# Deepening the expert pipeline of a linear-attention and mixture-of-experts kernel from three stages to four, with a new assignment of PSUM banks

A Trainium2 kernel in raw Bass, reviewed for correctness before it was run.

## The reference

~~~python
import numpy as np
import jax
import jax.numpy as jnp
def _softmax(x, axis=-1):
    return jax.nn.softmax(x, axis=axis)
def _gelu(x):
    return jax.nn.gelu(x, approximate=True)
def _silu(x):
    return jax.nn.silu(x)
def _sigmoid(x):
    return jax.nn.sigmoid(x)
def _layernorm(x, axis=-1, eps=1e-05):
    m = jnp.mean(x, axis=axis, keepdims=True)
    v = jnp.var(x, axis=axis, keepdims=True)
    return (x - m) / jnp.sqrt(v + eps)
def _scatter_add(tgt, idx, src, axis=0):
    return tgt.at[idx].add(src)
def _segment_sum(src, seg, n):
    return jax.ops.segment_sum(src, seg, n)
kernel_name = 'mk_seq_preln_d1_jaxref_r8_30cbd6'
def setup_inputs(seed: int=0):
    np.random.seed(seed)
    _w = jnp.asarray
    def _L0_attn_setup():
        import jax, jax.numpy as jnp
        import numpy as np
        DIM = 128
        B, N = (8, 512)
        EPS = 1e-06
        key = jax.random.key(seed)
        k1, k2, k3, k4 = jax.random.split(key, 4)
        x = jax.random.normal(k1, (B, N, DIM), dtype=jnp.float32)
        s = 1.0 / np.sqrt(DIM)
        W_qkv = jax.random.uniform(k2, (3 * DIM, DIM), jnp.float32, -s, s)
        W_out = jax.random.uniform(k3, (DIM, DIM), jnp.float32, -s, s)
        b_out = jax.random.uniform(k4, (DIM,), jnp.float32, -s, s)
        return {'x': x, 'W_qkv': W_qkv, 'W_out': W_out, 'b_out': b_out}
    _L0_attn_in = _L0_attn_setup()
    def _L0_ffn_setup():
        import math
        import jax, jax.numpy as jnp
        from jax import lax
        import numpy as np
        E = 16
        K = 2
        CF = 1.25
        key = jax.random.key(seed)
        k0, k1, k2, k3, k4 = jax.random.split(key, 5)
        B, S, D, H = (2, 256, 128, 128)
        scale = 0.02
        return {'x': jax.random.normal(k0, (B, S, D), dtype=jnp.float32), 'router_w': jax.random.normal(k1, (D, E), dtype=jnp.float32) * scale, 'gate_w': jax.random.normal(k2, (E, D, H), dtype=jnp.float32) * scale, 'up_w': jax.random.normal(k3, (E, D, H), dtype=jnp.float32) * scale, 'down_w': jax.random.normal(k4, (E, H, D), dtype=jnp.float32) * scale}
    _L0_ffn_in = _L0_ffn_setup()
    _d = {'L0_attn_x': _L0_attn_in['x'], 'L0_attn_W_qkv': _L0_attn_in['W_qkv'], 'L0_attn_W_out': _L0_attn_in['W_out'], 'L0_attn_b_out': _L0_attn_in['b_out'], 'L0_ffn_router_w': _L0_ffn_in['router_w'], 'L0_ffn_gate_w': _L0_ffn_in['gate_w'], 'L0_ffn_up_w': _L0_ffn_in['up_w'], 'L0_ffn_down_w': _L0_ffn_in['down_w']}
    _x0 = _d['L0_attn_x']
    _d['L0_attn_x'] = jax.random.normal(jax.random.fold_in(jax.random.key(seed), 1), (16, 256, 128), dtype=_x0.dtype)
    del _x0
    return _d
def reference(L0_attn_x, L0_attn_W_qkv, L0_attn_W_out, L0_attn_b_out, L0_ffn_router_w, L0_ffn_gate_w, L0_ffn_up_w, L0_ffn_down_w):
    def _L0_attn_ref(x, W_qkv, W_out, b_out):
        import jax, jax.numpy as jnp
        import numpy as np
        DIM = 128
        B, N = (8, 512)
        EPS = 1e-06
        qkv = jnp.einsum('bnd,ed->bne', x, W_qkv)
        q, k, v = jnp.split(qkv, 3, axis=-1)
        q = jax.nn.relu(q) + EPS
        k = jax.nn.relu(k) + EPS
        kv = jnp.einsum('bnd,bne->bde', k, v)
        z = 1.0 / (jnp.einsum('bnd,bd->bn', q, k.sum(axis=1)) + EPS)
        attn = jnp.einsum('bnd,bde,bn->bne', q, kv, z)
        return jnp.einsum('bne,fe->bnf', attn, W_out) + b_out
    def _L0_ffn_ref(x, router_w, gate_w, up_w, down_w):
        import math
        import jax, jax.numpy as jnp
        from jax import lax
        import numpy as np
        E = 16
        K = 2
        CF = 1.25
        B, S, D = x.shape
        xf = x.reshape(-1, D)
        T = B * S
        capacity = max(1, math.ceil(T * K / E * CF))
        Cbuf = K * capacity
        logits = xf @ router_w
        probs = jax.nn.softmax(logits, axis=-1)
        w, idx = lax.top_k(probs, K)
        oh = jax.nn.one_hot(idx, E, dtype=w.dtype)
        rank = jnp.cumsum(oh, axis=0) - oh
        myrank = jnp.sum(rank * oh, axis=-1)
        keep = myrank < capacity
        w = jnp.where(keep, w, 0.0)
        flat_e = idx.reshape(-1)
        flat_w = w.reshape(-1)
        keep_f = keep.reshape(-1)
        tok = jnp.repeat(jnp.arange(T, dtype=jnp.int32), K)
        ohk = jax.nn.one_hot(flat_e, E, dtype=jnp.int32) * keep_f[:, None].astype(jnp.int32)
        pos = jnp.cumsum(ohk, axis=0) - ohk
        slot = jnp.sum(pos * ohk, axis=-1)
        e_idx = jnp.where(keep_f, flat_e, E)
        dispatch = jnp.full((E + 1, Cbuf), T, dtype=jnp.int32).at[e_idx, slot].set(tok)
        wbuf = jnp.zeros((E + 1, Cbuf), dtype=w.dtype).at[e_idx, slot].set(flat_w)
        dispatch = dispatch[:E]
        wbuf = wbuf[:E]
        x_pad = jnp.concatenate([xf, jnp.zeros((1, D), xf.dtype)], axis=0)
        xe = x_pad[dispatch]
        gate = jnp.einsum('ecd,edh->ech', xe, gate_w)
        up = jnp.einsum('ecd,edh->ech', xe, up_w)
        hidden = jax.nn.silu(gate) * up
        out = jnp.einsum('ech,ehd->ecd', hidden, down_w)
        out = out * wbuf[:, :, None]
        combined = jnp.zeros((T + 1, D), dtype=xf.dtype).at[dispatch.reshape(-1)].add(out.reshape(-1, D))
        return combined[:T].reshape(B, S, D)
    x = L0_attn_x
    x = x + _L0_attn_ref(_layernorm(x, axis=-1), L0_attn_W_qkv, L0_attn_W_out, L0_attn_b_out)
    x = x + _L0_ffn_ref(_layernorm(x, axis=-1), L0_ffn_router_w, L0_ffn_gate_w, L0_ffn_up_w, L0_ffn_down_w)
    return x
_drawn_inputs = setup_inputs
def setup_inputs(seed=0):
    import zlib
    import numpy as np
    out = dict(_drawn_inputs(seed))
    spreads = {}
    factors = {'L0_ffn_router_w': 8.0, 'L0_ffn_gate_w': 8.0, 'L0_ffn_up_w': 8.0, 'L0_ffn_down_w': 8.0}
    for name, (base, spread) in spreads.items():
        noise = np.random.default_rng([zlib.crc32(name.encode()), seed]).standard_normal(out[name].shape)
        drawn = base * np.exp(spread * noise) if base else spread * noise
        out[name] = jnp.asarray(drawn.astype(out[name].dtype))
    for name, factor in factors.items():
        out[name] = (out[name] * factor).astype(out[name].dtype)
    return out
~~~

## The kernel before

This version passed the check below.

Parts that the change does not touch are left out, as marked.

~~~python
import concourse.bass as bass
from concourse import mybir
from concourse.alu_op_type import AluOpType as ALU
from contextlib import ExitStack
BLK = 128
def sizes(tokens, experts, choices):
    cap = -(-tokens * choices * 5 // (experts * 4))
    pitch = 2 * tokens
    rows = experts * pitch + BLK
    return cap, pitch, rows
def linear_attention_moe(nc, x, w_qkv, w_out, b_out, router_w, gate_w, up_w, down_w,
                         xbuf, y2, out):
    F32, BF16 = mybir.dt.float32, mybir.dt.bfloat16
    I32, U32 = mybir.dt.int32, mybir.dt.uint32
    ACT = mybir.ActivationFunctionType
    AX = mybir.AxisListType.X
    P = 128
    NB, N, D = x.shape
    TB = N // P
    NT = NB * TB
    E = router_w.shape[1]
    K = 2
    NTOK = NB * N
    CAP, PITCH, _ = sizes(NTOK, E, K)
    SPARE = E * PITCH
    LEV = NTOK // BLK
    W = D + 2
    FIRST, TOKEN = D, D + 1
    R = 4
    XNR = 8
    DE = D + E
    VC = D + 2 * E
    ATT_EPS, LN_EPS = 1e-6, 1e-5
    WAKE = 10
    EARLY = 10
    U = 8
    PAIRS = U // 2
    FIRSTS = E // U
    STATIC = K * NTOK // BLK // U
    MINTURNS = STATIC + 1
    MAXN = K * NTOK // BLK + E
    NFULL = -(-(K * NTOK - E * (BLK - 1)) // BLK)
    TAILTURN = FIRSTS + (NFULL - E) // U
    NL = LEV * E
    XR, YR, WR = 8, 16, 8
    HALF = NT // 2
    CHUNKS = (0, 1, 4, 10, 16)
    GROUPS = (0, 1, 4, 7, 10, 13, 16)
    with ExitStack() as ctx:
        def sb(name, shape, dt=F32):
            return ctx.enter_context(nc.sbuf_tensor(name, shape, dt))
        def sem(name):
            return ctx.enter_context(nc.semaphore(name))
        banks = [ctx.enter_context(nc.psum_tensor(f"bank{i}", [P, 512], F32)) for i in range(8)]
# ... lines 55 to 83 left out
        tailrows = sb("tailrows", [P, W])
        xs = sb("xs", [P, NT, DE])
        xa = sb("xa", [P, NT, DE])
        xf = sb("xf", [P, NT, W])
        slots = sb("slots", [P, NT * K], U32)
        oh = sb("oh", [P, NT, K, E], BF16)
        seen = sb("seen", [P, NT + 1, K, E], BF16)
        top8 = sb("top8", [P, NT, 8])
        ez = sb("ez", [P, NT, E + K])
        esum = sb("esum", [P, NT])
        rsum = sb("rsum", [P, NT])
        wraw = sb("wraw", [P, NT, K])
        under = sb("under", [P, HALF, K, E])
        kept = sb("kept", [P, NT, K])
        wts = sb("wts", [P, NT, K])
        st1 = sb("st1", [P, NT, 6])
        mv1 = sb("mv1", [P, NT, 2])
        lv1 = sb("lv1", [P, NT])
        rs1 = sb("rs1", [P, NT])
        sd1 = sb("sd1", [P, NT])
        nb1 = sb("nb1", [P, NT])
        st2 = sb("st2", [P, R, TB, 6])
        mv2 = sb("mv2", [P, R, TB, 2])
        lv2 = sb("lv2", [P, R, TB])
        rs2 = sb("rs2", [P, NT])
# ... lines 109 to 130 left out
        rowp = sb("rowp", [P, 1])
        blocks = sb("blocks", [P, 1])
        turns_i = sb("turns_i", [P, 1], I32)
        row_i = sb("row_i", [1, P], I32)
        last = sb("last", [P, 1])
        last_i = sb("last_i", [1, NB], I32)
        eblk_i = sb("eblk_i", [P, P], I32)
        eblk = sb("eblk", [P, P])
        xe = sb("xe", [P, XR, W])
        ew = sb("ew", [P, WR, 3 * D])
        xeT = sb("xeT", [P, 2, 2 * P])
        sg = sb("sg", [P, 2, 2 * P])
        hT = sb("hT", [P, 2, 2 * P])
        ye = sb("ye", [P, YR, D])
        dst = sb("dst", [P, YR], U32)
        yg = sb("yg", [P, NT, K, D])
        d_w, d_bias, d_ew = sem("d_w"), sem("d_bias"), sem("d_ew")
        d_x = [sem(f"d_x{i}") for i in range(4)]
        c_pool, c_dve, c_tail = sem("c_pool"), sem("c_dve"), sem("c_tail")
        c_w, c_wc = sem("c_w"), sem("c_wc")
        names = ("st1 ag1 ln1 rs1 sd1 nb1 xb xn T cT K V Q k v lx q M ms O den zz x1 st2 ag2 ln2 rs2 nb2 xf mx ix oh tag "
                 "s1 s2 rank sel slots").split()
        S = {n: sem("a_" + n) for n in names}
        d_sc_early, d_sc = sem("d_sc_early"), sem("d_sc")
        t_names = ("early_ps done firstrow firsts cnt_ps tail full left levels whole active starts cum blocks turns rowv match rowp rows_ps rows eblk tables "
                   "batch_ps in_batch last_in last last_ps lasts z zs ez esum rsum wraw rank_ps under kept wts").split()
        T = {n: sem("t_" + n) for n in t_names}
        d_tail, d_tails = sem("d_tail"), sem("d_tails")
        d_xe = [sem(f"d_xe{i}") for i in range(XR)]
        d_ye = [sem(f"d_ye{i}") for i in range(YR)]
        B = {n: sem("b_" + n) for n in "xeT_ps xeT ew dst gu_ps sg hT y_ps ye".split()}
# ... lines 162 to 165 left out
        d_out = sem("d_out")
        def need(eng, s, n):
            if n > 0:
                eng.wait_ge(s, n)
# ... lines 170 to 172 left out
        out_t = out.rearrange("b (t p) d -> p (b t) d", p=P)
        def at(stage, q):
            if 0 <= q < NB:
                stage(q)
        STEPS = range(0, NB + 2)
# ... lines 178 to 182 left out
        def table_of(eng, tab, i, last):
            at = tab[0:1, U * i:U * i + U] if isinstance(i, int) else tab[0:1, bass.ds(U * i, U)]
            return nc.values_load_multi_w_load_instructions(
                at, engines=[eng.engine], min_val=0, max_val=last,
                skip_runtime_bounds_check_because="DVE makes the table from the experts' numbers and PITCH")[1]
        def later(i):
            return i - FIRSTS
        def turns_of(eng):
            eng.wait_ge(T["tables"], 1)
            return eng.value_load(turns_i[0:1, 0:1], min_val=0, max_val=FIRSTS - (-MAXN // U) - MINTURNS) + MINTURNS
        def pairs_to(eng, i, p):
            return 4 * i + p if isinstance(i, int) else eng.snap(4 * i + p)
        def slot_of(i, u, ring):
            return (U * i + u) % ring if isinstance(i, int) else u
        def landed(eng, i, u, ring, more=0):
            if isinstance(i, int):
                return 16 * ((U * i + u) // ring + more)
            return eng.snap(16 * i + 16 * (STATIC * U // ring - STATIC + more))
        def held(eng, i):
            if not isinstance(i, int):
                eng.sem_inc(b_held, 1)
        def in_turns(eng, step):
            for m in range(PAIRS * STATIC + 2):
                step([(divmod(m - k, PAIRS) if 0 <= m - k < PAIRS * STATIC else None) for k in range(3)])
            with eng.Fori(STATIC, turns_of(eng)) as i:
                for m in range(PAIRS + 2):
                    step([((i, m - k) if 0 <= m - k < PAIRS else None) for k in range(3)])
        def add_choice(k, j, signal):
            nc.vector.scalar_tensor_tensor(out=xa[:, j, 0:D], in0=yg[:, j, k, :], scalar=wts[:, j, k:k + 1], in1=xa[:, j, 0:D],
                                           op0=ALU.mult, op1=ALU.add).then_inc(signal, 1)
        @block.sync
        def _(sp):
            for c in range(4):
                some = slice(TB * CHUNKS[c], TB * CHUNKS[c + 1])
                sp.dma_start(xs[:, some, 0:D], x_t[:, some, :]).then_inc(d_x[c], 16)
                if c == 0:
                    sp.dma_start(bias_bc[:, 0:D], b_out.rearrange("(a d) -> a d", a=1).to_broadcast([P, D])).then_inc(d_bias, 16)
            sp.dma_start(ew_sb[:, 0:E, 0:D], gate_w.rearrange("e d h -> d e h")).then_inc(d_ew, 16)
            sp.dma_start(ew_sb[:, 0:E, D:2 * D], up_w.rearrange("e d h -> d e h")).then_inc(d_ew, 16)
# ... lines 222 to 224 left out
            def load_turn(i, rows):
                for u in range(U):
                    if u % 2 == 0 and (not isinstance(i, int) or i > 0):
                        sp.wait_ge(B["xeT_ps"], pairs_to(sp, i, u // 2 + 1 - PAIRS))
                        held(sp, i)
                        sp.wait_ge(B["dst"], pairs_to(sp, i, u // 2 + 1 - PAIRS))
                        held(sp, i)
                    v = slot_of(i, u, XR)
                    sp.dma_start(xe[:, v, :], xbuf[bass.ds(rows[u], BLK), :]).then_inc(d_xe[v], 16)
            def empty_tails(part):
                some = E // (TAILTURN - FIRSTS)
# ... lines 236 to 261 left out
        def _(pool):
            nc.gpsimd.memset(zeros[:, :], 0.0).then_inc(c_pool, 1)
            nc.gpsimd.memset(ident[:, :], 0.0).then_inc(c_pool, 1)
            nc.gpsimd.memset(tri_f[:, :], 1.0).then_inc(c_pool, 1)
            nc.gpsimd.memset(tailrows[:, :], 0.0).then_inc(c_pool, 1)
# ... lines 267 to 283 left out
            def scatter_rows(g):
# ... lines 285 to 287 left out
                for c in range(TB * K):
                    t, col = TB * g + c // K, (TB * g) * K + c
                    nc.gpsimd.indirect_dma_start(
                        out=xbuf, out_offset=bass.IndirectOffsetOnAxis(ap=slots[:, col:col + 1], axis=0),
                        in_=xf[:, t, :], in_offset=None,
                        bounds_check=last_row, oob_is_err=False).then_inc(d_sc_early if g < EARLY else d_sc, 16)
            for g in range(NB):
                scatter_rows(g)
            def scatter_turn(i):
                for u in range(U):
                    v = slot_of(i, u, YR)
                    if u % 2 == 0:
                        pool.wait_ge(B["ye"], pairs_to(pool, i, u // 2 + 1))
                        held(pool, i)
                    nc.gpsimd.indirect_dma_start(
# ... lines 303 to 311 left out
        def _(act):
# ... lines 313 to 325 left out
            def cast(name, src, q, dst_ap, psum):
                act.wait_ge(S[src], q + 1)
                nc.scalar.activation(dst_ap, psum, ACT.Copy).then_inc(S[name], 1)
            def xn_of(q):
                act.wait_ge(S["nb1"], group_of(q) + 1)
# ... lines 331 to 364 left out
            LOGS = {(0, "cT"): 1, (1, "rs2"): 2, (5, "v"): 3, (6, "ln2"): 4, (7, "ln2"): 5}
            AHEAD = {(0, "lx"): 1, (0, "ms"): 2, (2, "lx"): 3, (2, "xf"): 4, (3, "rs2"): 5, (5, "cT"): 6, (6, "cT"): 7, (7, "xf"): 8,
# ... lines 367 to 377 left out
            act.wait_ge(c_w, 1)
            nc.scalar.activation(wall[:, D + 2 * D + E:], banks[6][:, 0:E], ACT.Copy).then_inc(c_wc, 1)
            nc.scalar.activation(woT[:, 0:D], banks[7][:, 2 * D:3 * D], ACT.Copy).then_inc(c_wc, 1)
            nc.scalar.activation(wall[:, 0:2 * D], banks[7][:, 0:2 * D], ACT.Copy).then_inc(c_wc, 1)
            act.wait_ge(c_w, 2)
            nc.scalar.activation(woT[:, D:], banks[6][:, E:2 * E], ACT.Copy).then_inc(c_wc, 1)
            nc.scalar.activation(bias_bc[:, D:], banks[6][:, 2 * E:3 * E], ACT.Copy).then_inc(c_wc, 1)
            xnT_copy(0)
            act.wait_ge(c_w, 3)
            nc.scalar.activation(wall[:, 2 * D:2 * D + DE], banks[5][:, 0:DE], ACT.Copy).then_inc(c_wc, 1)
            for s in STEPS:
                at(v_copy, s - 1)
# ... lines 390 to 398 left out
                in_between(s, "rs2")
                at(m_copy, s - 1)
                in_between(s, "ms")
                at(xf_of, s - 2)
                in_between(s, "xf")
                if s == NB:
                    exponentials(0)
            exponentials(1)
            nc.scalar.activation(warm[:, :], ln_eps[:, :], ACT.Silu)
            def xeT_copy(i, p):
                act.wait_ge(B["xeT_ps"], pairs_to(act, i, p + 1))
                held(act, i)
                nc.scalar.activation(xeT[:, p % 2, :], banks[p % 2][:, 0:2 * P], ACT.Copy).then_inc(B["xeT"], 1)
            def silu(i, p):
                act.wait_ge(B["gu_ps"], pairs_to(act, i, p + 1))
                held(act, i)
                nc.scalar.activation(sg[:, p % 2, :], banks[2 + p % 2][:, 0:2 * P], ACT.Silu).then_inc(B["sg"], 1)
            def y_copy(i, p):
                v = slot_of(i, 2 * p, YR)
                for u in (0, 1):
                    n = landed(act, i, 2 * p + u, YR)
                    if not isinstance(i, int) or n > 0:
                        act.wait_ge(d_ye[v + u], n)
                        held(act, i)
                act.wait_ge(B["y_ps"], pairs_to(act, i, p + 1))
                held(act, i)
                nc.scalar.activation(ye[:, v:v + 2, :], banks[4 + p % 2][:, 0:2 * D].rearrange("p (b d) -> p b d", b=2),
                                     ACT.Copy).then_inc(B["ye"], 1)
            def step(now):
                for stage, pair in zip((xeT_copy, silu, y_copy), now):
                    if pair is not None:
                        stage(*pair)
            in_turns(act, step)
            for g in range(NB):
                act.wait_ge(f_out, TB * (g + 1))
                act.dma_start(out_t[:, tiles(g), :], xa[:, tiles(g), 0:D]).then_inc(d_out, 16)
            act.wait_ge(d_out, 16 * NB)
        @block.vector
        def _(dve):
            nc.vector.memset(ln_eps[:, :], LN_EPS).then_inc(c_dve, 1)
            nc.vector.memset(ones_bf[:, :], 1.0).then_inc(c_dve, 1)
            nc.vector.memset(vsb[:, :, :, 0], 1.0).then_inc(c_dve, 1)
# ... lines 441 to 449 left out
            nc.vector.tensor_copy(place1[:, :], part_i[:, :]).then_inc(c_dve, 1)
            nc.vector.tensor_scalar(step_f[:, :], step_i[:, :], float(BLK - 1), None, ALU.add).then_inc(c_dve, 1)
            nc.vector.tensor_copy(rowc[:, 0:NL], rowc_i[:, :]).then_inc(c_dve, 1)
            nc.vector.tensor_scalar(center[:, :], ident[:, :], -1.0 / D, None, ALU.add).then_inc(c_dve, 1)
            dve.wait_ge(c_dve, 15)
            nc.vector.tensor_tensor(pick[:, :, :], iota_e[:, 0:NB].unsqueeze(1).to_broadcast([P, NB, NB]),
# ... lines 456 to 466 left out
            def first_offsets(c):
                some = slice(TB * GROUPS[c], TB * GROUPS[c + 1])
                dve.wait_ge(S["rs1"], c + 1)
                nc.vector.scalar_tensor_tensor(out=nb1[:, some], in0=mv1[:, some, 0], scalar=-1.0, in1=rs1[:, some],
                                               op0=ALU.mult, op1=ALU.mult).then_inc(S["nb1"], 1)
            def add_bias(q):
                if q == 0:
# ... lines 474 to 488 left out
            def den_of(q):
                dve.wait_ge(S["O"], q + 1)
                nc.vector.tensor_scalar(den[:, q % R, :], attention_sums(q)[:, :, 0], ATT_EPS, None, ALU.add).then_inc(S["den"], 1)
            def zz_of(q):
                dve.wait_ge(S["den"], q + 1)
# ... lines 494 to 512 left out
            def nb2_of(q):
                dve.wait_ge(S["rs2"], q + 1)
                nc.vector.scalar_tensor_tensor(out=nb2[:, q % R, :], in0=mv2[:, q % R, :, 0], scalar=-1.0, in1=rs2[:, tiles(q)],
                                               op0=ALU.mult, op1=ALU.mult).then_inc(S["nb2"], 1)
            def top_of(q):
                dve.wait_ge(S["x1"], q + 1)
# ... lines 519 to 541 left out
            def sel_of(q):
                dve.wait_ge(S["rank"], q + 1)
                rows = banks[7][:, 0:TB * E].rearrange("p (t e) -> p t e", t=TB)
                nc.vector.tensor_tensor(sel[:, q % R, :, :, :], rows.unsqueeze(2).to_broadcast([P, TB, K, E]), oh[:, tiles(q), :, :],
                                        ALU.mult).then_inc(S["sel"], 1)
            def slots_of(q):
                dve.wait_ge(S["sel"], q + 1)
# ... lines 549 to 551 left out
            def early_blocks():
                dve.wait_ge(T["early_ps"], 1)
                nc.vector.tensor_scalar(done[:, :], banks[6][:, 0:E], float(BLK), None, ALU.is_ge).then_inc(T["done"], 1)
                dve.wait_ge(T["done"], 1)
                nc.vector.tensor_tensor(firstrow[:, :], done[:, :], rowc[:, 0:E], ALU.mult).then_inc(T["firstrow"], 1)
                dve.wait_ge(T["firstrow"], 1)
                nc.vector.tensor_scalar(firstrow_i[:, :], firstrow[0:1, :], float(SPARE), None, ALU.add).then_inc(T["firsts"], 1)
            def differences(part):
                t = halves[part]
# ... lines 561 to 565 left out
                nc.vector.tensor_tensor(ez[:, t, :], ez[:, t, :], rs2[:, t].unsqueeze(2).to_broadcast([P, n, E + K]),
                                        ALU.mult).then_inc(T["zs"], 1)
            STATS = {(0, "den"): (1, 2), (0, "x1"): (3,), (0, "s1"): (4,), (1, "den"): (5,), (1, "x1"): (6,), (1, "st2"): (7,), (1, "ix"): (8,),
                     (3, "den"): (9,), (3, "s1"): (10,), (4, "den"): (11,), (4, "slots"): (12,), (6, "den"): (13,), (6, "s1"): (14,),
                     (7, "x1"): (15,)}
            OFFSETS = {(0, "q"): 1, (1, "xb"): 2, (5, "ix"): 3, (8, "ix"): 4, (8, "sel"): 5}
# ... lines 572 to 612 left out
            nc.vector.tensor_tensor(tail_i[:, :], cnt, base_e[:, :], ALU.add).then_inc(T["tail"], 1)
            nc.vector.tensor_scalar(whole_i[:, :], cnt, 0.5 - BLK / 2, 1.0 / BLK, ALU.add, ALU.mult).then_inc(T["levels"], 1)
            nc.vector.tensor_tensor(active[:, 0:NL].rearrange("p (b e) -> p b e", b=LEV), cnt.unsqueeze(1).to_broadcast([P, LEV, E]),
                                    step_f[:, :].unsqueeze(2).to_broadcast([P, LEV, E]), ALU.is_gt).then_inc(T["full"], 1)
            dve.wait_ge(T["levels"], 1)
            nc.vector.tensor_scalar(whole[:, :], whole_i[:, :], float(BLK), None, ALU.mult).then_inc(T["whole"], 1)
            dve.wait_ge(T["full"], 1)
            nc.vector.tensor_tensor(active[:, 0:E], active[:, 0:E], done[:, :], ALU.subtract).then_inc(T["active"], 1)
            dve.wait_ge(T["whole"], 1)
            nc.vector.tensor_tensor(active[:, NL:], cnt, whole[:, :], ALU.is_gt).then_inc(T["left"], 1)
            nc.vector.tensor_tensor(rowc[:, NL:], whole[:, :], rowc[:, 0:E], ALU.add).then_inc(T["starts"], 1)
            dve.wait_ge(d_ew, 48)
            def places():
                dve.wait_ge(T["left"], 1)
                dve.wait_ge(T["active"], 1)
                nc.vector.tensor_tensor_scan(cum[:, :], ones_l[:, :], active[:, :], 0.0, ALU.mult, ALU.add).then_inc(T["cum"], 1)
                dve.wait_ge(T["starts"], 1)
                nc.vector.tensor_tensor(rowv[:, :], active[:, :], rowc[:, :], ALU.mult).then_inc(T["rowv"], 1)
                dve.wait_ge(T["cum"], 1)
                nc.vector.tensor_scalar(blocks[:, :], cum[:, NL + E - 1:], float((MINTURNS - FIRSTS) * U), None, ALU.max).then_inc(T["blocks"], 1)
            def rows_of_places():
                dve.wait_ge(T["rowv"], 1)
                nc.vector.scalar_tensor_tensor(out=match[:, :], in0=cum[:, :], scalar=place1[:, 0:1], in1=rowv[:, :],
                                               op0=ALU.is_equal, op1=ALU.mult).then_inc(T["match"], 1)
                dve.wait_ge(T["blocks"], 1)
                nc.vector.tensor_scalar(turns_i[:, :], blocks[:, :], 1.0 / U, 0.5 - 0.5 / U - MINTURNS + FIRSTS, ALU.mult,
# ... lines 639 to 641 left out
            def tables():
                dve.wait_ge(T["rows_ps"], 1)
                nc.vector.tensor_scalar(row_i[:, :], banks[7][0:1, 0:P], float(SPARE), None, ALU.add).then_inc(T["rows"], 1)
                nc.vector.tensor_scalar(eblk_i[:, :], banks[7][:, 0:P], float(SPARE), 1.0 / PITCH, ALU.add, ALU.mult).then_inc(T["eblk"], 1)
                dve.wait_ge(T["eblk"], 1)
                dve.wait_ge(T["turns"], 1)
                nc.vector.tensor_copy(eblk[:, :], eblk_i[:, :]).then_inc(T["tables"], 1)
            def weights(i, p):
# ... lines 650 to 653 left out
                for u in (2 * p, 2 * p + 1):
                    v = slot_of(i, u, WR)
                    if not isinstance(i, int) or i > FIRSTS:
                        dve.wait_ge(B["y_ps"], pairs_to(dve, i, p + 1 - PAIRS))
                        held(dve, i)
                    ins = nc.vector.tensor_copy(ew[:, v, :], ew_sb[:, bass.ds(experts[u], 1), :].rearrange("p o h -> p (o h)"))
                ins.then_inc(B["ew"], 1)
            def expert_of(i, u):
                if not isinstance(i, int):
                    return eblk[:, bass.ds(U * later(i) + u, 1)]
                n = U * i + u
                return iota_e[:, n:n + 1] if i < FIRSTS else eblk[:, n - E:n - E + 1]
            def targets(i, p):
                for u in (2 * p, 2 * p + 1):
                    r, w = slot_of(i, u, XR), slot_of(i, u, YR)
                    dve.wait_ge(d_xe[r], landed(dve, i, u, XR, 1))
                    held(dve, i)
                    n = landed(dve, i, u, YR)
                    if not isinstance(i, int) or n > 0:
                        dve.wait_ge(d_ye[w], n)
                        held(dve, i)
                    ins = nc.vector.tensor_scalar(dst[:, w:w + 1], xe[:, r, FIRST:FIRST + 1], expert_of(i, u), xe[:, r, TOKEN:TOKEN + 1],
                                                  ALU.not_equal, ALU.add)
                ins.then_inc(B["dst"], 1)
            def hidden(i, p):
                dve.wait_ge(B["sg"], pairs_to(dve, i, p + 1))
                held(dve, i)
                nc.vector.tensor_tensor(hT[:, p % 2, :], sg[:, p % 2, :], banks[2 + p % 2][:, 2 * P:4 * P], ALU.mult).then_inc(B["hT"], 1)
            def blocks_of_batches():
                ahead = match[0:NB, :]
                dve.wait_ge(T["batch_ps"], 1)
                dve.wait_ge(T["rowp"], 1)
                c = banks[7][0:NB, 0:E]
                nc.vector.tensor_tensor(ahead[:, 0:NL].rearrange("p (b e) -> p b e", b=LEV), c.unsqueeze(1).to_broadcast([NB, LEV, E]),
                                        step_f[0:NB, :].unsqueeze(2).to_broadcast([NB, LEV, E]), ALU.is_gt)
                nc.vector.tensor_tensor(ahead[:, NL:], c, whole[0:NB, :], ALU.is_gt).then_inc(T["in_batch"], 1)
            def last_blocks():
                ahead = match[0:NB, :]
                dve.wait_ge(T["in_batch"], 1)
                nc.vector.tensor_tensor(ahead[:, :], ahead[:, :], cum[0:NB, :], ALU.mult).then_inc(T["last_in"], 1)
                dve.wait_ge(T["last_in"], 1)
                nc.vector.tensor_reduce(last[0:NB, :], ahead[:, :], AX, ALU.max).then_inc(T["last"], 1)
            def lasts_row():
                dve.wait_ge(T["last_ps"], 1)
                nc.vector.tensor_scalar(last_i[:, :], banks[7][0:1, 0:NB], float(E), None, ALU.add).then_inc(T["lasts"], 1)
            def sums_of_choices():
                dve.wait_ge(T["ez"], 2)
                nc.vector.reduce_sum(esum[:, :], ez[:, :, 0:E], AX).then_inc(T["esum"], 1)
            def inverse_sums():
                dve.wait_ge(T["esum"], 1)
                nc.vector.reciprocal(rsum[:, :], esum[:, :]).then_inc(T["rsum"], 1)
            def raw_weights():
                dve.wait_ge(T["rsum"], 1)
                nc.vector.tensor_tensor(wraw[:, :, :], ez[:, :, E:E + K], rsum[:, :].unsqueeze(2).to_broadcast([P, NT, K]),
                                        ALU.mult).then_inc(T["wraw"], 1)
            def under_capacity(h):
                need(dve, T["kept"], h)
                dve.wait_ge(T["rank_ps"], h + 1)
                ranks = banks[6 + h][:, 0:HALF * K * E].rearrange("p (t k e) -> p t k e", t=HALF, k=K)
                nc.vector.scalar_tensor_tensor(out=under[:, :, :, :], in0=ranks, scalar=float(CAP),
                                               in1=oh[:, h * HALF:(h + 1) * HALF, :, :], op0=ALU.is_lt,
                                               op1=ALU.mult).then_inc(T["under"], 1)
            def kept_tokens(h):
                dve.wait_ge(T["under"], h + 1)
                nc.vector.reduce_sum(kept[:, h * HALF:(h + 1) * HALF, :], under[:, :, :, :], AX).then_inc(T["kept"], 1)
            def kept_weights():
                dve.wait_ge(T["wraw"], 1)
                dve.wait_ge(T["kept"], 2)
                nc.vector.tensor_tensor(wts[:, :, :], wraw[:, :, :], kept[:, :, :], ALU.mult).then_inc(T["wts"], 1)
            experts = []
            def step(now):
                if now[0] is not None:
                    if not isinstance(now[0][0], int) or now[0][0] >= FIRSTS:
                        weights(*now[0])
                    targets(*now[0])
                if now[1] is None:
                    return
                hidden(*now[1])
# ... lines 732 to 742 left out
                    last_blocks()
                if now[1] == (2, 1):
                    lasts_row()
                if now[1] == (3, 0):
                    sums_of_choices()
                if now[1] == (3, 1):
                    inverse_sums()
                    raw_weights()
                if now[1] == (3, 2):
                    under_capacity(0)
                if now[1] == (3, 3):
                    kept_tokens(0)
                if now[1] == (4, 0):
                    under_capacity(1)
                if now[1] == (4, 1):
                    kept_tokens(1)
                if now[1] == (4, 2):
                    kept_weights()
            in_turns(dve, step)
            dve.wait_ge(T["wts"], 1)
            for g in range(NB):
                dve.wait_ge(d_yg[g], 16)
                for j in range(TB * g, TB * g + TB):
                    add_choice(0, j, f_sum)
                for j in range(TB * g, TB * g + TB):
                    dve.wait_ge(f_sum, j + 1)
                    add_choice(1, j, f_out)
        @block.tensor
        def _(pe):
            mm = nc.tensor.matmul
            pe.wait_ge(c_pool, 1)
            for _ in range(WAKE):
                mm(banks[5][:, 0:D], zeros[:, :], zeros[:, :], start=True, stop=True)
            pe.wait_ge(c_pool, 12)
            pe.wait_ge(d_w, 64)
# ... lines 778 to 780 left out
            nc.tensor.transpose(banks[7][:, D:2 * D], wqkv_sb[:, 1, :], ident[:, :])
            nc.tensor.transpose(banks[7][:, 0:D], wqkv_sb[:, 0, :], ident[:, :]).then_inc(c_w, 1)
            pe.wait_ge(c_wc, 1)
            mm(banks[6][:, E:2 * E], wout_sb[:, :], wall[:, 3 * D + E:], start=True, stop=True)
            mm(banks[6][:, 2 * E:3 * E], bias_col[:, 0:1].to_broadcast([P, P]), wall[:, 3 * D + E:], start=True, stop=True).then_inc(c_w, 1)
            def transposes(bank, src, name):
                for j in range(TB):
# ... lines 788 to 808 left out
            def q_of(q):
                pe.wait_ge(S["cT"], q + 1)
                need(pe, S["q"], q)
                mm(banks[3][:, 0:N], wall[:, 0:D], xnT[:, q % R, :], start=True, stop=True).then_inc(S["Q"], 1)
            def m_of(q):
                pe.wait_ge(S["k"], q + 1)
# ... lines 815 to 843 left out
            pe.wait_ge(c_wc, 4)
            mm(banks[5][:, 0:DE], wqkv_sb[:, 2, :], woT[:, :], start=True, stop=True).then_inc(c_w, 1)
            for s in STEPS:
                if s > 0:
# ... lines 848 to 861 left out
            def rows_everywhere():
                pe.wait_ge(T["rowp"], 1)
                mm(banks[7][:, 0:P], rowp[:, 0:1].to_broadcast([P, P]), ident[:, :], start=True, stop=True).then_inc(T["rows_ps"], 1)
            def counts_by_batch():
                pe.wait_ge(c_dve, 16)
                pe.wait_ge(T["tables"], 1)
                for g in range(NB):
                    for k in range(K):
                        ins = mm(banks[7][0:NB, 0:E], pick[:, g, :], seen[:, TB * (g + 1), k, :], start=(g == 0 and k == 0),
                                 stop=(g == NB - 1 and k == K - 1))
                ins.then_inc(T["batch_ps"], 1)
            def lasts_in_a_row():
                pe.wait_ge(T["last"], 1)
                mm(banks[7][0:1, 0:NB], last[0:NB, 0:1], ident[0:NB, 0:NB], start=True, stop=True).then_inc(T["last_ps"], 1)
            def ranks_by_choice(h):
                pe.wait_ge(T["full"], 1)
                pe.wait_ge(T["left"], 1)
                pe.wait_ge(T["lasts"], 1)
                r = banks[6 + h][:, 0:HALF * K * E]
                t = slice(h * HALF, (h + 1) * HALF)
                mm(r, before[:, :], oh[:, t, :, :].rearrange("p t k e -> p (t k e)"), start=True, stop=False)
                mm(r, ones_bf[:, :], seen[:, t, :, :].rearrange("p t k e -> p (t k e)"), start=False, stop=True).then_inc(T["rank_ps"], 1)
            def transposed(i, p):
                for u in (0, 1):
                    v = slot_of(i, 2 * p + u, XR)
                    pe.wait_ge(d_xe[v], landed(pe, i, 2 * p + u, XR, 1))
                    held(pe, i)
                if not isinstance(i, int) or 4 * i + p >= 2:
                    pe.wait_ge(B["xeT"], pairs_to(pe, i, p - 1))
                    held(pe, i)
                for u in (0, 1):
                    v = slot_of(i, 2 * p + u, XR)
                    ins = nc.tensor.transpose(banks[p % 2][:, u * P:(u + 1) * P], xe[:, v, 0:D], ident[:, :])
                ins.then_inc(B["xeT_ps"], 1)
            def weights_of(i, u):
                return ew_sb[:, U * i + u, :] if isinstance(i, int) and i < FIRSTS else ew[:, slot_of(i, u, WR), :]
            def gate_up(i, p):
                pe.wait_ge(B["xeT"], pairs_to(pe, i, p + 1))
                held(pe, i)
                if not isinstance(i, int) or i >= FIRSTS:
                    pe.wait_ge(B["ew"], pairs_to(pe, i, p + 1 - PAIRS * FIRSTS))
                    held(pe, i)
                if not isinstance(i, int) or 4 * i + p >= 2:
                    pe.wait_ge(B["hT"], pairs_to(pe, i, p - 1))
                    held(pe, i)
                for u in (0, 1):
                    for c in range(2):
                        ins = mm(banks[2 + p % 2][:, (2 * c + u) * P:(2 * c + u + 1) * P],
                                 weights_of(i, 2 * p + u)[:, c * D:(c + 1) * D], xeT[:, p % 2, u * P:(u + 1) * P],
                                 start=True, stop=True)
                ins.then_inc(B["gu_ps"], 1)
            def down(i, p):
                pe.wait_ge(B["hT"], pairs_to(pe, i, p + 1))
                held(pe, i)
                if not isinstance(i, int) or 4 * i + p >= 2:
                    pe.wait_ge(B["ye"], pairs_to(pe, i, p - 1))
                    held(pe, i)
                for u in (0, 1):
                    ins = mm(banks[4 + p % 2][:, u * D:(u + 1) * D], hT[:, p % 2, u * P:(u + 1) * P],
                             weights_of(i, 2 * p + u)[:, 2 * D:], start=True, stop=True)
                ins.then_inc(B["y_ps"], 1)
            def step(now):
                for stage, pair in zip((transposed, gate_up, down), now):
                    if pair is not None:
                        stage(*pair)
                if now[0] is None or not isinstance(now[0][0], int):
                    return
                if now[0] == (0, 3):
                    rows_everywhere()
                if now[0] == (1, 2):
                    counts_by_batch()
                if now[0] == (2, 1):
                    lasts_in_a_row()
                if now[0] == (2, 2):
                    ranks_by_choice(0)
                if now[0] == (3, 0):
                    ranks_by_choice(1)
            in_turns(pe, step)
            last_static = STATIC - YR // U
            for v in range(YR):
                pe.wait_ge(d_ye[v], 16 * (last_static * U // YR))
            pe.sem_inc(b_landed, last_static * U)
            for i in range(last_static, STATIC):
                for u in range(U):
                    pe.wait_ge(d_ye[slot_of(i, u, YR)], landed(pe, i, u, YR, 1))
                    pe.sem_inc(b_landed, 1)
            with pe.Fori(STATIC, turns_of(pe)) as i:
                for u in range(U):
                    pe.wait_ge(d_ye[u], landed(pe, i, u, YR, 1))
                    pe.sem_inc(b_held, 1)
                    pe.sem_inc(b_landed, 1)
_INS = ['L0_attn_x', 'L0_attn_W_qkv', 'L0_attn_W_out', 'L0_attn_b_out', 'L0_ffn_router_w',
        'L0_ffn_gate_w', 'L0_ffn_up_w', 'L0_ffn_down_w']
def kernel(**inputs):
# ... lines 956 to 961 left out
    for name in _INS:
        a = _np.ascontiguousarray(inputs[name])
        arrays[f"in_{name}_dram"] = a
        args.append(nc.dram_tensor(f"in_{name}_dram", a.shape, _mybir.dt.from_np(a.dtype), kind="ExternalInput").ap())
    f32 = _mybir.dt.float32
    D = inputs['L0_attn_x'].shape[-1]
    E, K = inputs['L0_ffn_router_w'].shape[1], 2
    T = inputs['L0_attn_x'].shape[0] * inputs['L0_attn_x'].shape[1]
    _, _, rows = sizes(T, E, K)
    xbuf = nc.dram_tensor("expert_rows", (rows, D + 2), f32).ap()
    y2 = nc.dram_tensor("expert_results", (K * T, D), f32).ap()
    out = nc.dram_tensor("out_0_dram", tuple(inputs['L0_attn_x'].shape), f32, kind="ExternalOutput").ap()
# ... lines 974 to 977 left out
~~~

## The change

The change moves the down projection one step later, so that TensorE need not wait for the SiLU product of a recent pair. Gate and up results get four PSUM banks (2 to 5) and `hT` gets four slots, one per pair of a turn. The transposes share bank 0, the down results alternate between banks 1 and 6, and both rank computations take turns in bank 7. `under` becomes bf16, which holds its zeros and ones exactly and gives back part of the space `hT` takes.

~~~diff
--- before.py
+++ after.py
@@ -92,9 +92,9 @@
         ez = sb("ez", [P, NT, E + K])
         esum = sb("esum", [P, NT])
         rsum = sb("rsum", [P, NT])
         wraw = sb("wraw", [P, NT, K])
-        under = sb("under", [P, HALF, K, E])
+        under = sb("under", [P, HALF, K, E], BF16)
         kept = sb("kept", [P, NT, K])
         wts = sb("wts", [P, NT, K])
         st1 = sb("st1", [P, NT, 6])
         mv1 = sb("mv1", [P, NT, 2])
@@ -139,9 +139,9 @@
         xe = sb("xe", [P, XR, W])
         ew = sb("ew", [P, WR, 3 * D])
         xeT = sb("xeT", [P, 2, 2 * P])
         sg = sb("sg", [P, 2, 2 * P])
-        hT = sb("hT", [P, 2, 2 * P])
+        hT = sb("hT", [P, PAIRS, 2 * P])
         ye = sb("ye", [P, YR, D])
         dst = sb("dst", [P, YR], U32)
         yg = sb("yg", [P, NT, K, D])
         d_w, d_bias, d_ew = sem("d_w"), sem("d_bias"), sem("d_ew")
@@ -201,13 +201,13 @@
         def held(eng, i):
             if not isinstance(i, int):
                 eng.sem_inc(b_held, 1)
         def in_turns(eng, step):
-            for m in range(PAIRS * STATIC + 2):
-                step([(divmod(m - k, PAIRS) if 0 <= m - k < PAIRS * STATIC else None) for k in range(3)])
+            for m in range(PAIRS * STATIC + 3):
+                step([(divmod(m - k, PAIRS) if 0 <= m - k < PAIRS * STATIC else None) for k in range(4)])
             with eng.Fori(STATIC, turns_of(eng)) as i:
-                for m in range(PAIRS + 2):
-                    step([((i, m - k) if 0 <= m - k < PAIRS else None) for k in range(3)])
+                for m in range(PAIRS + 3):
+                    step([((i, m - k) if 0 <= m - k < PAIRS else None) for k in range(4)])
         def add_choice(k, j, signal):
             nc.vector.scalar_tensor_tensor(out=xa[:, j, 0:D], in0=yg[:, j, k, :], scalar=wts[:, j, k:k + 1], in1=xa[:, j, 0:D],
                                            op0=ALU.mult, op1=ALU.add).then_inc(signal, 1)
         @block.sync
@@ -407,13 +407,13 @@
             nc.scalar.activation(warm[:, :], ln_eps[:, :], ACT.Silu)
             def xeT_copy(i, p):
                 act.wait_ge(B["xeT_ps"], pairs_to(act, i, p + 1))
                 held(act, i)
-                nc.scalar.activation(xeT[:, p % 2, :], banks[p % 2][:, 0:2 * P], ACT.Copy).then_inc(B["xeT"], 1)
+                nc.scalar.activation(xeT[:, p % 2, :], banks[0][:, 0:2 * P], ACT.Copy).then_inc(B["xeT"], 1)
             def silu(i, p):
                 act.wait_ge(B["gu_ps"], pairs_to(act, i, p + 1))
                 held(act, i)
-                nc.scalar.activation(sg[:, p % 2, :], banks[2 + p % 2][:, 0:2 * P], ACT.Silu).then_inc(B["sg"], 1)
+                nc.scalar.activation(sg[:, p % 2, :], banks[2 + p][:, 0:2 * P], ACT.Silu).then_inc(B["sg"], 1)
             def y_copy(i, p):
                 v = slot_of(i, 2 * p, YR)
                 for u in (0, 1):
                     n = landed(act, i, 2 * p + u, YR)
@@ -421,12 +421,12 @@
                         act.wait_ge(d_ye[v + u], n)
                         held(act, i)
                 act.wait_ge(B["y_ps"], pairs_to(act, i, p + 1))
                 held(act, i)
-                nc.scalar.activation(ye[:, v:v + 2, :], banks[4 + p % 2][:, 0:2 * D].rearrange("p (b d) -> p b d", b=2),
+                nc.scalar.activation(ye[:, v:v + 2, :], banks[1 + p % 2 * 5][:, 0:2 * D].rearrange("p (b d) -> p b d", b=2),
                                      ACT.Copy).then_inc(B["ye"], 1)
             def step(now):
-                for stage, pair in zip((xeT_copy, silu, y_copy), now):
+                for stage, pair in zip((xeT_copy, silu, y_copy), (now[0], now[1], now[3])):
                     if pair is not None:
                         stage(*pair)
             in_turns(act, step)
             for g in range(NB):
@@ -677,9 +677,9 @@
                 ins.then_inc(B["dst"], 1)
             def hidden(i, p):
                 dve.wait_ge(B["sg"], pairs_to(dve, i, p + 1))
                 held(dve, i)
-                nc.vector.tensor_tensor(hT[:, p % 2, :], sg[:, p % 2, :], banks[2 + p % 2][:, 2 * P:4 * P], ALU.mult).then_inc(B["hT"], 1)
+                nc.vector.tensor_tensor(hT[:, p, :], sg[:, p % 2, :], banks[2 + p][:, 2 * P:4 * P], ALU.mult).then_inc(B["hT"], 1)
             def blocks_of_batches():
                 ahead = match[0:NB, :]
                 dve.wait_ge(T["batch_ps"], 1)
                 dve.wait_ge(T["rowp"], 1)
@@ -708,9 +708,9 @@
                                         ALU.mult).then_inc(T["wraw"], 1)
             def under_capacity(h):
                 need(dve, T["kept"], h)
                 dve.wait_ge(T["rank_ps"], h + 1)
-                ranks = banks[6 + h][:, 0:HALF * K * E].rearrange("p (t k e) -> p t k e", t=HALF, k=K)
+                ranks = banks[7][:, 0:HALF * K * E].rearrange("p (t k e) -> p t k e", t=HALF, k=K)
                 nc.vector.scalar_tensor_tensor(out=under[:, :, :, :], in0=ranks, scalar=float(CAP),
                                                in1=oh[:, h * HALF:(h + 1) * HALF, :, :], op0=ALU.is_lt,
                                                op1=ALU.mult).then_inc(T["under"], 1)
             def kept_tokens(h):
@@ -751,13 +751,13 @@
                 if now[1] == (3, 2):
                     under_capacity(0)
                 if now[1] == (3, 3):
                     kept_tokens(0)
-                if now[1] == (4, 0):
+                if now[1] == (4, 1):
                     under_capacity(1)
-                if now[1] == (4, 1):
+                if now[1] == (4, 2):
                     kept_tokens(1)
-                if now[1] == (4, 2):
+                if now[1] == (4, 3):
                     kept_weights()
             in_turns(dve, step)
             dve.wait_ge(T["wts"], 1)
             for g in range(NB):
@@ -876,23 +876,24 @@
             def ranks_by_choice(h):
                 pe.wait_ge(T["full"], 1)
                 pe.wait_ge(T["left"], 1)
                 pe.wait_ge(T["lasts"], 1)
-                r = banks[6 + h][:, 0:HALF * K * E]
+                need(pe, T["under"], h)
+                r = banks[7][:, 0:HALF * K * E]
                 t = slice(h * HALF, (h + 1) * HALF)
                 mm(r, before[:, :], oh[:, t, :, :].rearrange("p t k e -> p (t k e)"), start=True, stop=False)
                 mm(r, ones_bf[:, :], seen[:, t, :, :].rearrange("p t k e -> p (t k e)"), start=False, stop=True).then_inc(T["rank_ps"], 1)
             def transposed(i, p):
                 for u in (0, 1):
                     v = slot_of(i, 2 * p + u, XR)
                     pe.wait_ge(d_xe[v], landed(pe, i, 2 * p + u, XR, 1))
                     held(pe, i)
-                if not isinstance(i, int) or 4 * i + p >= 2:
-                    pe.wait_ge(B["xeT"], pairs_to(pe, i, p - 1))
+                if not isinstance(i, int) or 4 * i + p >= 1:
+                    pe.wait_ge(B["xeT"], pairs_to(pe, i, p))
                     held(pe, i)
                 for u in (0, 1):
                     v = slot_of(i, 2 * p + u, XR)
-                    ins = nc.tensor.transpose(banks[p % 2][:, u * P:(u + 1) * P], xe[:, v, 0:D], ident[:, :])
+                    ins = nc.tensor.transpose(banks[0][:, u * P:(u + 1) * P], xe[:, v, 0:D], ident[:, :])
                 ins.then_inc(B["xeT_ps"], 1)
             def weights_of(i, u):
                 return ew_sb[:, U * i + u, :] if isinstance(i, int) and i < FIRSTS else ew[:, slot_of(i, u, WR), :]
             def gate_up(i, p):
@@ -900,29 +901,31 @@
                 held(pe, i)
                 if not isinstance(i, int) or i >= FIRSTS:
                     pe.wait_ge(B["ew"], pairs_to(pe, i, p + 1 - PAIRS * FIRSTS))
                     held(pe, i)
-                if not isinstance(i, int) or 4 * i + p >= 2:
-                    pe.wait_ge(B["hT"], pairs_to(pe, i, p - 1))
+                if not isinstance(i, int) or i > 0:
+                    pe.wait_ge(B["hT"], pairs_to(pe, i, p + 1 - PAIRS))
                     held(pe, i)
                 for u in (0, 1):
                     for c in range(2):
-                        ins = mm(banks[2 + p % 2][:, (2 * c + u) * P:(2 * c + u + 1) * P],
+                        ins = mm(banks[2 + p][:, (2 * c + u) * P:(2 * c + u + 1) * P],
                                  weights_of(i, 2 * p + u)[:, c * D:(c + 1) * D], xeT[:, p % 2, u * P:(u + 1) * P],
                                  start=True, stop=True)
                 ins.then_inc(B["gu_ps"], 1)
             def down(i, p):
                 pe.wait_ge(B["hT"], pairs_to(pe, i, p + 1))
                 held(pe, i)
+                if isinstance(i, int) and (i, p) == (0, 1):
+                    pe.wait_ge(T["left"], 1)
                 if not isinstance(i, int) or 4 * i + p >= 2:
                     pe.wait_ge(B["ye"], pairs_to(pe, i, p - 1))
                     held(pe, i)
                 for u in (0, 1):
-                    ins = mm(banks[4 + p % 2][:, u * D:(u + 1) * D], hT[:, p % 2, u * P:(u + 1) * P],
+                    ins = mm(banks[1 + p % 2 * 5][:, u * D:(u + 1) * D], hT[:, p, u * P:(u + 1) * P],
                              weights_of(i, 2 * p + u)[:, 2 * D:], start=True, stop=True)
                 ins.then_inc(B["y_ps"], 1)
             def step(now):
-                for stage, pair in zip((transposed, gate_up, down), now):
+                for stage, pair in zip((transposed, gate_up, down), (now[0], now[1], now[3])):
                     if pair is not None:
                         stage(*pair)
                 if now[0] is None or not isinstance(now[0][0], int):
                     return
@@ -933,9 +936,9 @@
                 if now[0] == (2, 1):
                     lasts_in_a_row()
                 if now[0] == (2, 2):
                     ranks_by_choice(0)
-                if now[0] == (3, 0):
+                if now[0] == (4, 1):
                     ranks_by_choice(1)
             in_turns(pe, step)
             last_static = STATIC - YR // U
             for v in range(YR):
~~~

## The check

The check is the build for the chip, then a run in the instruction-level simulator with its race detector on. The run must end, and the outputs must be finite and agree with the reference within bounds. The ways it can end:

A. it passes
B. a data race: two accesses to the same memory (SBUF, PSUM or DRAM) that nothing orders, a PSUM bank conflict among them
C. a semaphore race: a wait that different increments can meet, or an increment or clear that is not ordered with a wait and can change what the wait sees
D. deadlock or hang: instructions wait on each other for ever, whether the build finds the cycle, the simulator stops, or the run times out
E. NaN or inf turns up in an output or on the way
F. wrong values: finite, but they differ from the reference by more than the check allows
G. a read of memory that was never written or still holds another tile's data, or an access out of bounds
H. the build refuses the kernel: no space, an operand or instruction that the hardware rules do not allow, or a check of the builder such as low-precision accumulation
I. the chip stops the program with an error

## The review, before the run

Sizes: NB=16, NT=32, E=16, PAIRS=4, FIRSTS=2, STATIC=8. Number the pairs m = 4i+p. At step m, PE runs transposed(m), gate_up(m-1), down(m-3). ACT runs xeT_copy(m), silu(m-1), y_copy(m-3). DVE runs weights(m), targets(m), hidden(m-1).

**Checked and found safe**
- Bank 0: transposed(m) waits `B["xeT"]` ≥ m, so the single bank has been copied out.
- `xeT`, two slots: xeT_copy(m) waits for transposed(m). That follows gate_up(m-2) in PE order, and the Trainium skill's TensorE page says matmuls complete in program order.
- Banks 2 to 5: gate_up(m) waits `pairs_to(pe, i, p + 1 - PAIRS)`, so hidden(m-4) is done, and silu(m-4) before it. In turn 0, PE's rank and count matmuls for the last batch should already follow DVE's last attention reads. Some of those lines are not shown.
- Banks 1 and 6: down(m) waits `B["ye"]` ≥ m-1, so y_copy(m-2) is done. The counts in bank 6 are covered by the new `T["left"]` wait and by DVE order behind `hT`.
- `hT`, four slots: hidden(m) needs gate_up(m) at PE step m+1. Down(m-4) ran at step m-1.
- `ew`: weights(m) waits `y_ps` ≥ m-3, which is down(m-4).
- Bank 7: ranks(0) waits `lasts`, and ranks(1) at step 17 waits `under` ≥ 1, raised in DVE step 15. under_capacity(1) in step 18 waits `rank_ps` ≥ 2 and `kept` ≥ 1. There is no cycle.
- `in_turns` has three drain steps, and `held` counts per dynamic turn are unchanged.
- `under` in bf16 holds only 0 and 1, and the reduction writes fp32 `kept`.
- SBUF grows by 2 KiB for `hT` and shrinks by 1 KiB for `under`. The total cannot be fully counted from what is shown.

**The place of least trust: `sg`**
`sg` still has two slots: `sg[:, p % 2, :]`. Silu(m) overwrites the slot that hidden(m-2) reads. `silu` waits only for `B["gu_ps"]` ≥ m+1.

Before the change, gate_up(m) waited `pairs_to(pe, i, p - 1)` on `hT`. That meant hidden(m-2) was done, and it protected `sg` as well as the PSUM bank. The new wait covers only hidden(m-4), and turn 0 has none, because of `i > 0`.

From turn 2 on, another path saves it. Gate_up(m) waits `B["ew"]` for weights(m), which follows hidden(m-2) in DVE order. That wait is guarded by `i >= FIRSTS`, so turns 0 and 1 lack it.

Take m = 2. Silu(2) writes `sg[:, 0, :]`, which hidden(0) reads.
- PE before gate_up(2): transposed(0) to transposed(3), gate_up(0), gate_up(1). None of these waits for hidden(0). Down(0), which does wait for `hT` ≥ 1, is issued after gate_up(2) in step 3.
- ACT before silu(2): xeT_copy(0) to xeT_copy(3), silu(0), silu(1). Y_copy(0) comes after silu(2) in the same step.
- SP: the `B["dst"]` wait in `load_turn` is skipped for i = 0.

So nothing orders the ACT write of silu(2) after the DVE read of hidden(0). In turn 1, m = 4 needs hidden(2). The direct waits give hidden(0) from `hT` ≥ 1 and hidden(1) through down(1), and only the table work's waits could add more. In dynamic turns the `ew` wait and the per-turn drain suffice.

The race detector should report this write-after-read on `sg` in the first turn. Four slots for `sg`, if SBUF has room for them, or a wait on `B["hT"]` in `silu`, would close it.

Chances: A 6%, B 84%, C 1%, D 2%, E 1%, F 2%, G 1%, H 3%, I 0%.
Forecast: B

## The result

The version failed with a data race.

~~~text
RaceCondition: Single-core race (core 0)
WRITE(sg) without proper synchronization with prior op READ(sg) which is DVE instruction #459, but this WRITE is only synchronized with DVE instructions through #447.
Prior Instruction I-2810 : DVE TensorTensor wait:S[b_sg]>=1 out=[dt.float32@hT_set:[[1024, 128], [1, 256]]] in=[dt.float32@sg_set:[[512, 128], [1, 256]], dt.float32@bank2_set+256:[[512, 128], [1, 256]]] op=AluOpType.mult  update:S[b_hT]++1
Current Instruction I-1649 : ACT Activation wait:S[b_gu_ps]>=3 out=[dt.float32@sg_set:[[512, 128], [1, 256]]] in=[dt.float32@bank4_set:[[512, 128], [1, 256]], 0, 1, 0] func=ActivationFunctionType.Silu  update:S[b_sg]++1
~~~

## The repair

A later version passed the same check. Against the failing version:

~~~diff
--- before.py
+++ after.py
@@ -406,18 +406,21 @@
             exponentials(1)
             nc.scalar.activation(warm[:, :], ln_eps[:, :], ACT.Silu)
             def xeT_copy(i, p):
                 act.wait_ge(B["xeT_ps"], pairs_to(act, i, p + 1))
                 held(act, i)
                 nc.scalar.activation(xeT[:, p % 2, :], banks[0][:, 0:2 * P], ACT.Copy).then_inc(B["xeT"], 1)
             def silu(i, p):
                 act.wait_ge(B["gu_ps"], pairs_to(act, i, p + 1))
                 held(act, i)
+                if not isinstance(i, int) or 4 * i + p >= 2:
+                    act.wait_ge(B["hT"], pairs_to(act, i, p - 1))
+                    held(act, i)
                 nc.scalar.activation(sg[:, p % 2, :], banks[2 + p][:, 0:2 * P], ACT.Silu).then_inc(B["sg"], 1)
             def y_copy(i, p):
                 v = slot_of(i, 2 * p, YR)
                 for u in (0, 1):
                     n = landed(act, i, 2 * p + u, YR)
                     if not isinstance(i, int) or n > 0:
                         act.wait_ge(d_ye[v + u], n)
                         held(act, i)
                 act.wait_ge(B["y_ps"], pairs_to(act, i, p + 1))
~~~

## Why

**The fault.** `silu` writes `sg[:, p % 2, :]`, a ring of two slots, and `hidden` reads the same slot on another engine. Silu of pair m, with m = 4i + p, may therefore write only after hidden(m-2) has read. `silu` itself waits only for `B["gu_ps"]`, so that order had to reach it through TensorE.

Before the change it did, by more than one path.
- `gate_up` waited `pe.wait_ge(B["hT"], pairs_to(pe, i, p - 1))` when `4 * i + p >= 2`. For pair 2 that is `hT` ≥ 1, which hidden(0) raises.
- down(0), which also waits `hT` ≥ 1, was in TensorE's step 2, and gate_up(2) was in step 3. ScalarE's y_copy(0), which waits for down(0), was likewise in its step 2, ahead of silu(2) in step 3.

The change removed all of these for the first turn. The gate PSUM now has four banks, so the wait became `if not isinstance(i, int) or i > 0:` with `pairs_to(pe, i, p + 1 - PAIRS)`. That distance suits banks 2 to 5, but in turn 0 `gate_up` has no wait on `hT` at all. The `down` stage moved to `now[3]`, so down(0) now stands in step 3, behind gate_up(2), and y_copy(0) stands behind silu(2). `hT` and the gate banks were widened to four; `sg` was not.

**The message.** The write waits `S[b_gu_ps]>=3`. In `silu` the bound is 4i + p + 1, so i = 0 and p = 2. It reads `bank4_set`, which is `banks[2 + p]`, and writes slot 0 of `sg`. The read waits `S[b_sg]>=1`, so it is hidden(0): it reads slot 0 of `sg` and `bank2_set+256`.

TensorE reaches gate_up(2) through transposed(0) to transposed(3), gate_up(0) and gate_up(1). ScalarE reaches silu(2) through xeT_copy(0) to xeT_copy(3), silu(0) and silu(1). None of these waits for a product of `hidden`. The report agrees: the write is ordered behind DVE instructions through #447, and the read is #459.

**The repair.** It adds a wait in `silu`:

`if not isinstance(i, int) or 4 * i + p >= 2:`
`act.wait_ge(B["hT"], pairs_to(act, i, p - 1))`

For pair 2 the bound is 1, so hidden(0) has finished before slot 0 is written. In general `hT` ≥ m-1 means hidden(0) to hidden(m-2) are done, because VectorE runs them in order. Pairs 0 and 1 use fresh slots and need no wait. hidden(m-2) needs silu(m-2), which precedes silu(m) on ScalarE, and the repaired version passed the check, so the run met no deadlock.

This cures the fault: the writer now waits for the reader of its own slot, and TensorE keeps its longer lead. The `held(act, i)` that follows does nothing in a static turn. In a dynamic turn it adds one to `b_held`, as the kernel does after its other waits there. The wait before it is what orders `sg`. `xeT_copy` and `y_copy` are only context.

**Not settled.** The report names only pair 2, so the run does not say which later pairs raced. From turn 2 on, gate_up(m) waits `B["ew"]` for weights(m), which follows hidden(m-2) in VectorE's order. By that argument those turns were already safe, but no run tests it separately. Four slots in `sg` would match the four-deep wait in `gate_up`; not run.

## On a chip

It can do harm on a chip: if silu(2) wrote slot 0 before hidden(0) had read it, `hT` for pair 0 would multiply the gate of pair 2 by the up product of pair 0, giving finite wrong values. This rests on the code and on the Trainium skill's Architecture page, which says that engines run in parallel and that unsynchronised access to the same memory is a real hazard. How often the timing would let it happen is not shown.

## The review in hindsight

The forecast was right in letter, buffer and pair. The deciding step was to treat `sg` as a ring of its own, "`sg` still has two slots", and to ask which wait had been guarding it. The review then listed the expert stages that TensorE and ScalarE run before silu(2) and found no wait on hidden(0). That is the write and the read in the report. One of the two cures it offered, "a wait on `B["hT"]` in `silu`", is the repair.

There is one small flaw. It credits the earlier safety only to the wait in `gate_up`: "That meant hidden(m-2) was done, and it protected `sg` as well as the PSUM bank." Down(0) used to stand one TensorE step ahead of gate_up(2) and waited `hT` ≥ 1, so moving `down` to `now[3]` removed a second protection. The review states the new order of down(0) and gate_up(2) but does not say that the old order had covered the same slot.

## What to carry to other kernels

When a wait is relaxed because one buffer became deeper, list every buffer that the old wait protected, including those reached through a third engine, and check, for each, what now orders the reuse of its slots. Moving a stage later in a software pipeline also moves its waits, so redo the order for the first trips, where guards such as `i > 0` drop waits altogether. For a ring written by one engine and read by another, name the wait that holds the writer back until the reader of that slot is done.
